# A change to a kernel

A Trainium2 kernel in Tile for eight cores. Each change is traced through the code before it is run; then its result is given, and at the end why.

## The inputs

From the reference program:

~~~python
kernel_name = 'mk_conv_preact_d2_conv_nchw512_r2_324dd7'
~~~

The reference program's inputs, by name, type and shape, before any split over the cores:

~~~text
x: bfloat16 [4, 256, 32, 32]
L0_conv_h_qkv_w: bfloat16 [256, 384]
L0_conv_h_proj_w: bfloat16 [128, 128]
L0_conv_h_proj_b: bfloat16 [128]
L0_conv_l_q_w: bfloat16 [256, 128]
L0_conv_l_kv_w: bfloat16 [256, 256]
L0_conv_l_proj_w: bfloat16 [128, 128]
L0_conv_l_proj_b: bfloat16 [128]
L1_conv_weight: bfloat16 [256, 256, 3, 3]
L1_conv_bias: bfloat16 [256]
L1_conv_mask_weight: bfloat16 [256]
L1_conv_filter: bfloat16 [256, 1]
~~~

## The kernel

This version passes the check below. Lines that stand in the diff are not repeated here, as marked.

~~~python
import numpy as np
import ml_dtypes
from concourse import mybir, bass
from concourse.libnrt import logical_to_physical_core_id, PhysicalAddress
from concourse.kernels.custom_comms.operand import get_peer_info
F32 = mybir.dt.float32
BF = mybir.dt.bfloat16
ALU = mybir.AluOpType
ACT = mybir.ActivationFunctionType
AX = mybir.AxisListType
SCALE = 32 ** (-0.5)
MAGIC = 12582912.0
PXY, IX, FL, NT = 0, 50, 66, 68
def input_shard_spec():
    return {
        "x": (("core_a", "core_b"), None, None, None),
        "L1_conv_weight": (("core_a", "core_b", "hbm"), None, None, None),
    }
def _core_table():
    t = np.zeros((2, NT), np.float32)
    for h in range(2):
# ... lines 22 to 28 stand in the diff
def _const_bf():
    hsel = np.zeros((128, 4), np.float32)
    for p in range(128):
        hsel[p, p // 32] = 1.0
    return np.concatenate([np.eye(128, dtype=np.float32), hsel], 1).astype(ml_dtypes.bfloat16)
def _const_f32():
    g = np.zeros((128, 128), np.float32)
    for p in range(128):
        g[p, (p // 8) * 8:(p // 8) * 8 + 8] = 1.0 / 8192
    return g
def _peer(arm, r):
    base = int(arm.logical) - int(arm.logical) % 8
    return get_peer_info(arm.pa, PhysicalAddress.from_phys(logical_to_physical_core_id(base + r)))
def _to(p):
    return dict(pid=p.peer_pid, routing_id=p.peer_routing_id, dma_engine_mask=p.peer_dma_mask)
def kernel(tc, ins, outs):
# ... lines 45 to 50 stand in the diff
    with tc.sbuf_pool(name="sb", bufs=1) as sb, \
            tc.psum_pool(name="pbig", bufs=2) as pbig, \
            tc.psum_pool(name="pmm", bufs=2) as pmm, \
            tc.psum_pool(name="pcv", bufs=2) as pcv:
        def mm():
            return pmm.tile([128, 512], F32, name="mm")
        def cv():
            return pcv.tile([128, 512], F32, name="cv")
        wt_mine = sb.tile([128, 576], BF, name="wt_mine")
        wt = sb.tile([128, 8, 576], BF, name="wt")
        msg = [sb.tile([128, 70], F32, name=f"msg{i}") for i in range(2)]
# ... lines 62 to 102 stand in the diff
            nc.vector.memset(kz[:], 0.0)
# ... lines 104 to 124 stand in the diff
            me = sb.tile([128, 2, 2], F32, name="me")
            p2 = [sb.tile([128, 16, 16], F32, name=f"p2_{ct}") for ct in range(2)]
            for ct in range(2):
                p1 = sb.tile([128, 16, 32], F32, name=f"p1_{ct}")
                v = xf[ct][:].rearrange("p (a t c) -> p a t c", t=2, c=32)
                nc.vector.tensor_tensor(out=p1[:], in0=v[:, :, 0], in1=v[:, :, 1], op=ALU.add)
                w = p1[:].rearrange("p a (b t) -> p a b t", t=2)
                nc.vector.scalar_tensor_tensor(out=p2[ct][:], in0=w[:, :, :, 0], scalar=1.0, in1=w[:, :, :, 1],
# ... lines 133 to 138 stand in the diff
            nc.vector.tensor_copy(out=gm[:], in_=gps[:, 0:4].rearrange("p (a b) -> p a b", b=2))
            rs = sb.tile([128, 2], F32, name="rs")
            nb = sb.tile([128, 2], F32, name="nb")
            nc.vector.tensor_tensor(out=rs[:], in0=gm[:, :, 0], in1=gm[:, :, 0], op=ALU.mult)
            nc.vector.tensor_tensor(out=rs[:], in0=rs[:], in1=gm[:, :, 1], op=ALU.subtract)
            rstd(rs[:], rs[:])
# ... lines 145 to 150 stand in the diff
                return ap.rearrange("p (a r c) -> p r a c", r=2, c=32)
            for ct in range(2):
                nc.vector.tensor_scalar(out=pn[ct][:], in0=p2[ct][:].rearrange("p a b -> p (a b)"), scalar1=rs4[:, ct:ct + 1],
                                        scalar2=nb[:, ct:ct + 1], op0=ALU.mult, op1=ALU.add)
            nc.scalar.activation(out=xn[1][:].rearrange("p (r a c) -> p r a c", r=2, c=32), in_=par(xo[1][:]),
                                 func=ACT.Identity, scale=rs[:, 1:2], bias=nb[:, 1:2])
            nc.vector.tensor_scalar(out=xn[0][:].rearrange("p (r a c) -> p r a c", r=2, c=32), in0=par(xo[0][:]),
                                    scalar1=rs[:, 0:1], scalar2=nb[:, 0:1], op0=ALU.mult, op1=ALU.add)
            xnv = [xn[ct][:].rearrange("p (r w c) -> p r c w", r=2, c=2) for ct in range(2)]
            kps = mm()
            for ct in range(2):
                nc.tensor.matmul(kps[:, 0:256], lhsT=wkv[:, ct, 0:128], rhs=pn[ct][:], start=ct == 0, stop=ct == 1)
# ... lines 163 to 174 stand in the diff
                    for b in range(2):
                        for i in range(2):
                            h, blk = pr * 2 + i, b2 * 2 + b
                            nc.tensor.matmul(sps[:, i * 512 + b * 256:i * 512 + (b + 1) * 256],
# ... lines 179 to 186 stand in the diff
                for blk in range(4):
                    nc.tensor.matmul(nt[c:c + 64, blk * 128:(blk + 1) * 128], lhsT=nmxw[:, blk, c:c + 64], rhs=ident,
                                     start=True, stop=True)
                nc.scalar.copy(out=qa[pr][c:c + 64], in_=nt[c:c + 64])
            pt = sb.tile([128, 2, 4, 512], BF, name="pt")
            def probs(pr):
                for kb in range(2):
                    tps = pbig.tile([128, 1024], F32, name="big")
                    for i in range(2):
                        nc.tensor.matmul(tps[:, i * 512:(i + 1) * 512], lhsT=kz[:, pr * 2 + i, kb * 128:(kb + 1) * 128],
# ... lines 197 to 254 stand in the diff
            hs = sb.tile([128, 4, 4], F32, name="hs")
            scv = scp[:, 0:64].rearrange("p (n m h) -> p n m h", n=4, m=4)
# ... lines 257 to 333 stand in the diff
                nc.vector.scalar_tensor_tensor(out=nv[:], in0=g[:, 0:1], scalar=g[:, 0:1], in1=g[:, 1:2], op0=ALU.mult, op1=ALU.subtract)
                r = sb.tile([128, 1], F32, name=f"r{ct}")
                n_ = sb.tile([128, 1], F32, name=f"n{ct}")
# ... lines 337 to 343 stand in the diff
                nc.vector.tensor_scalar(out=z[:, 0:1], in0=z[:, 0:1], scalar1=r[:], scalar2=1e-9, op0=ALU.mult, op1=ALU.max)
                nc.vector.reciprocal(out=z[:, 0:1], in_=z[:, 0:1])
                mu = sb.tile([128, 2], F32, name=f"mu{ct}")
                nc.vector.tensor_scalar(out=mu[:], in0=z[:, 2:4], scalar1=r[:], scalar2=z[:, 0:1], op0=ALU.mult, op1=ALU.mult)
                nc.vector.tensor_scalar(out=mu[:], in0=mu[:], scalar1=1.0, scalar2=32.0, op0=ALU.max, op1=ALU.min)
                nc.vector.tensor_scalar(out=mu[:], in0=mu[:], scalar1=MAGIC, scalar2=MAGIC, op0=ALU.add, op1=ALU.subtract)
                nc.vector.tensor_scalar(out=ab[ct][:, 0:18], in0=tab[:, 0:18], scalar1=mu[:, 0:1], scalar2=None, op0=ALU.subtract)
                nc.vector.tensor_scalar(out=ab[ct][:, 18:50], in0=tab[:, 18:50], scalar1=mu[:, 1:2], scalar2=None, op0=ALU.subtract)
                nc.vector.scalar_tensor_tensor(out=ab[ct][:], in0=ab[ct][:], scalar=-1.0, in1=ab[ct][:], op0=ALU.mult, op1=ALU.max)
                nc.vector.tensor_scalar(out=ab[ct][:], in0=ab[ct][:], scalar1=nmw[:, ct:ct + 1], scalar2=0.5, op0=ALU.mult, op1=ALU.add)
            mk = [sb.tile([128, 18, 32], F32, name=f"mk{ct}") for ct in range(2)]
            pm = [sb.tile([128, 18, 32], BF, name=f"pm{ct}") for ct in range(2)]
            def apply(ct, lo_, hi):
                n = hi - lo_
                nc.vector.tensor_tensor(out=mk[ct][:, lo_:hi], in0=ab[ct][:, lo_:hi].unsqueeze(2).to_broadcast([128, n, 32]),
                                        in1=ab[ct][:, 18:50].unsqueeze(1).to_broadcast([128, n, 32]), op=ALU.add)
                nc.vector.scalar_tensor_tensor(out=pm[ct][:, lo_:hi].rearrange("p q c -> p (q c)"),
                                               in0=mk[ct][:, lo_:hi].rearrange("p q c -> p (q c)"), scalar=-1.0,
                                               in1=gx[ct][:, lo_ * 32:hi * 32], op0=ALU.max, op1=ALU.mult)
                if lo_ == 0:
                    nc.vector.scalar_tensor_tensor(out=xr[ct][:, 0:18:17, 1:33], in0=pm[ct][:, 0:2], scalar=0.0,
# ... lines 365 to 383 stand in the diff
                for t in range(9):
                    nc.tensor.matmul(cvp[o][:, ph * 512:ph * 512 + 256].rearrange("p (r c) -> p r c", c=32),
# ... lines 386 to 418 stand in the diff
~~~

## The check

Each version is built for the chip and then run in the instruction-level simulator with its race detector on. The run must end, and the outputs must be finite and agree with the reference within bounds. A version can fail by a data race, a semaphore race, a deadlock, NaN or inf, wrong values, a read of memory that it has not written, or a refusal by the build. The simulator fills memory that was never written with NaN and refuses most reads of bytes that still belong to an earlier tile. Tile gives a tile its slot at its first write; tiles of one tag take their slots in the order in which the code first writes them, while other ready work may be reordered; a deadlock over slots is found when the kernel is built.

## Change 1, to the kernel above

~~~diff
--- before.py
+++ after.py
@@ -22,7 +22,7 @@
         own = h * 16 + np.arange(16) + 1
         t[h, 0:18] = np.concatenate([[own[0] - 1, own[-1] + 1], own])
         t[h, 18:50] = np.arange(32) + 1
-        t[h, IX:IX + 16] = own
+        t[h, IX:IX + 16] = np.concatenate([own[0::2], own[1::2]])
         t[h, FL] = float(h == 1)
         t[h, FL + 1] = float(h == 0)
     return t
@@ -45,6 +45,8 @@
     nc = tc.nc
     x, out = ins["x"], outs[0]
     POOL = [mybir.EngineType.Pool]
+    STORE = POOL + [mybir.EngineType.SP, mybir.EngineType.Activation]
+    ORDERED = {mybir.EngineType.Pool, mybir.EngineType.PE, mybir.EngineType.Activation, mybir.EngineType.DVE, mybir.EngineType.SP}
     bfc = nc.inline_tensor(_const_bf())
     f32c = nc.inline_tensor(_const_f32())
     ctab = nc.inline_tensor(_core_table())
@@ -62,41 +64,43 @@
         xe = [sb.tile([128, 582], F32, name=f"xe{i}") for i in range(2)]
         recv = [sb.tile([128, 2, 8, 256], BF, name=f"recv{i}") for i in range(2)]
         with tc.collective(replica_groups=[list(range(8))],
-                           shared_outs=[wt[:]] + [t[:, 0:70] for t in xe] + [t[:] for t in recv], sems=11) as cc:
+                           shared_outs=[wt[:]] + [t[:, 0:70] for t in xe] + [t[:] for t in recv], sems=11) as cc, \
+                tc.manual_schedule(engines=ORDERED):
             xf = [sb.tile([128, 1024], BF, name=f"xf{i}") for i in range(2)]
             for ct, q in ((0, nc.sync), (1, nc.scalar)):
                 q.dma_start(out=xf[ct][:], in_=x[0, ct * 128:(ct + 1) * 128].rearrange("c h w -> c (h w)"))
+            nc.scalar.preload_act_table_set("natural_log_exp_and_others")
+            gmat = sb.tile([128, 128], F32, name="gmat")
+            nc.sync.dma_start(out=gmat[:], in_=f32c[:])
             half = nc.sync.partition_id() % 2
             cbf = sb.tile([128, 132], BF, name="cbf")
-            nc.scalar.dma_start(out=cbf[:], in_=bfc[:])
+            nc.gpsimd.dma_start(out=cbf[:], in_=bfc[:])
             ident, hsel = cbf[:, 0:128], cbf[:, 128:132]
-            gmat = sb.tile([128, 128], F32, name="gmat")
-            nc.scalar.dma_start(out=gmat[:], in_=f32c[:])
-            nc.scalar.preload_act_table_set("natural_log_exp_and_others")
             wkv = sb.tile([128, 2, 256], BF, name="wkv")
-            nc.sync.dma_start(out=wkv[:], in_=ins["L0_conv_l_kv_w"].rearrange("(t p) c -> p t c", p=128))
+            nc.scalar.dma_start(out=wkv[:], in_=ins["L0_conv_l_kv_w"].rearrange("(t p) c -> p t c", p=128))
             xo = [sb.tile([128, 512], BF, name=f"xo{i}") for i in range(2)]
             for ct in range(2):
                 nc.sync.dma_start(out=xo[ct][:].rearrange("p (r c) -> p r c", c=32),
                                   in_=x[0, ct * 128:(ct + 1) * 128, bass.ds(half * 16, 16), :])
             wlq = sb.tile([128, 2, 128], BF, name="wlq")
-            nc.sync.dma_start(out=wlq[:], in_=ins["L0_conv_l_q_w"].rearrange("(t p) c -> p t c", p=128))
+            nc.scalar.dma_start(out=wlq[:], in_=ins["L0_conv_l_q_w"].rearrange("(t p) c -> p t c", p=128))
+            whq = sb.tile([128, 2, 384], BF, name="whq")
+            nc.sync.dma_start(out=whq[:], in_=ins["L0_conv_h_qkv_w"].rearrange("(t p) c -> p t c", p=128))
             cw = sb.tile([32, 2304], BF, name="cw")
             nc.gpsimd.dma_start(out=cw[:], in_=ins["L1_conv_weight"].rearrange("o i a b -> o (i a b)"))
-            whq = sb.tile([128, 2, 384], BF, name="whq")
-            nc.sync.dma_start(out=whq[:], in_=ins["L0_conv_h_qkv_w"].rearrange("(t p) c -> p t c", p=128))
             tab = sb.tile([128, NT], F32, name="tab")
             nc.sync.dma_start(out=tab[:], in_=ctab[bass.ds(half, 1), :].to_broadcast([128, NT]))
             wlp = sb.tile([128, 128], BF, name="wlp")
             nc.sync.dma_start(out=wlp[:], in_=ins["L0_conv_l_proj_w"][:, :])
-            small = sb.tile([128, 8], BF, name="small")
-            for k, nm in ((4, "L1_conv_mask_weight"), (2, "L1_conv_bias")):
+            whp = sb.tile([128, 128], BF, name="whp")
+            nc.sync.dma_start(out=whp[:], in_=ins["L0_conv_h_proj_w"].rearrange("(h d) c -> d h c", h=4))
+            brow = sb.tile([1, 2, 128], BF, name="brow")
+            nc.sync.dma_start(out=brow[:, 0, :], in_=ins["L0_conv_h_proj_b"].rearrange("(o p) -> o p", o=1))
+            nc.sync.dma_start(out=brow[:, 1, :], in_=ins["L0_conv_l_proj_b"].rearrange("(o p) -> o p", o=1))
+            small = sb.tile([128, 6], BF, name="small")
+            for k, nm in ((2, "L1_conv_mask_weight"), (0, "L1_conv_bias")):
                 nc.gpsimd.dma_start(out=small[:, k:k + 2], in_=ins[nm].rearrange("(t p) -> p t", p=128))
-            nc.gpsimd.dma_start(out=small[:, 6:8], in_=ins["L1_conv_filter"].rearrange("(t p) o -> p (t o)", p=128))
-            nc.gpsimd.dma_start(out=small[:, 0:1], in_=ins["L0_conv_h_proj_b"].rearrange("(p o) -> p o", o=1))
-            nc.gpsimd.dma_start(out=small[:, 1:2], in_=ins["L0_conv_l_proj_b"].rearrange("(p o) -> p o", o=1))
-            whp = sb.tile([128, 128], BF, name="whp")
-            nc.gpsimd.dma_start(out=whp[:], in_=ins["L0_conv_h_proj_w"].rearrange("(h d) c -> d h c", h=4))
+            nc.gpsimd.dma_start(out=small[:, 4:6], in_=ins["L1_conv_filter"].rearrange("(t p) o -> p (t o)", p=128))
             warm = sb.tile([128, 512], BF, name="warm")
             nc.vector.memset(warm[:], 0.0)
             kz = sb.tile([128, 4, 256], BF, name="kz")
@@ -104,21 +108,16 @@
             for h in range(4):
                 p = (h * 32 + 64) % 128
                 nc.vector.memset(kz[p:p + 1, h, :], 1.0)
-            vz = sb.tile([128, 2, 640], BF, name="vz")
-            nc.vector.memset(vz[:], 0.0)
-            for o in (64, 256):
-                nc.vector.memset(vz[:, :, o:o + 320].rearrange("p k (h c) -> p k h c", c=160)[:, :, :, 0:32], 1.0)
-            nmxw = sb.tile([128, 4, 128], BF, name="nmxw")
-            nc.vector.memset(nmxw[:], 0.0)
             xr = [sb.tile([128, 18, 34], BF, name=f"xr{i}") for i in range(2)]
             for ct in range(2):
                 nc.vector.memset(xr[ct][:, :, 0:34:33], 0.0)
-                nc.vector.memset(msg[ct][:, 3:4], 0.0)
             eps = sb.tile([128, 1], F32, name="eps")
             nc.vector.memset(eps[:], 1e-5)
             wm = pbig.tile([128, 1024], F32, name="big")
-            for k in range(10):
-                nc.tensor.matmul(wm[:, 0:512], lhsT=warm[:, 0:128], rhs=warm[:], start=True, stop=True)
+            def heat(n):
+                for k in range(n):
+                    nc.tensor.matmul(wm[:, 0:512], lhsT=warm[:, 0:128], rhs=warm[:], start=True, stop=True)
+            heat(10)
             def rstd(dst, nv):
                 nc.scalar.activation(out=dst, in_=nv, func=ACT.Ln, bias=eps[:], scale=-1.0)
                 nc.scalar.activation(out=dst, in_=dst, func=ACT.Exp, scale=-0.5)
@@ -133,6 +132,10 @@
                                                op0=ALU.mult, op1=ALU.add, accum_out=me[:, ct, 0:1])
                 sq = sb.tile([128, 1024], BF, name="sq")
                 nc.scalar.activation(out=sq[:], in_=xf[ct][:], func=ACT.Square, accum_out=me[:, ct, 1:2])
+            nmxw = sb.tile([128, 4, 128], BF, name="nmxw")
+            nc.vector.memset(nmxw[:], 0.0)
+            onesw = sb.tile([128, 512], BF, name="onesw")
+            nc.vector.memset(onesw[:], 1.0)
             gps = mm()
             nc.tensor.matmul(gps[:, 0:4], lhsT=gmat[:], rhs=me[:].rearrange("p a b -> p (a b)"), start=True, stop=True)
             gm = sb.tile([128, 2, 2], F32, name="gm")
@@ -145,6 +148,13 @@
             rs4 = sb.tile([128, 2], F32, name="rs4")
             nc.vector.scalar_tensor_tensor(out=nb[:], in0=gm[:, :, 0], scalar=-1.0, in1=rs[:], op0=ALU.mult, op1=ALU.mult)
             nc.vector.tensor_scalar(out=rs4[:], in0=rs[:], scalar1=0.25, scalar2=None, op0=ALU.mult)
+            wps = cv()
+            wpb = wps[:].bitcast(BF)
+            cwv = cw[:].rearrange("o (i t) -> o i t", t=9)
+            for ct in range(2):
+                for t in range(9):
+                    nc.tensor.transpose(wpb[:, (ct * 9 + t) * 32:(ct * 9 + t + 1) * 32],
+                                        cwv[:, ct * 128:(ct + 1) * 128, t], cbf[0:32, 0:32])
             pn = [sb.tile([128, 256], BF, name=f"pn{i}") for i in range(2)]
             xn = [sb.tile([128, 512], BF, name=f"xn{i}") for i in range(2)]
             def par(ap):
@@ -163,12 +173,21 @@
             qps = mm()
             for ct in range(2):
                 nc.tensor.matmul(qps[:], lhsT=wlq[:, ct], rhs=xn[ct][:], start=ct == 0, stop=ct == 1)
-            for h in range(4):
-                e_ = nc.vector.tensor_copy if h < 2 else nc.scalar.copy
-                e_(out=kz[h * 32:(h + 1) * 32, h, :], in_=kps[h * 32:(h + 1) * 32, 0:256])
+            nc.scalar.copy(out=wt_mine[:], in_=wpb[:, 0:576])
+            def kcopy(eng, h):
+                eng(out=kz[h * 32:(h + 1) * 32, h, :], in_=kps[h * 32:(h + 1) * 32, 0:256])
             qa = [sb.tile([128, 512], BF, name=f"qa{i}") for i in range(2)]
-            nc.vector.tensor_copy(out=qa[0][0:64], in_=qps[0:64])
-            nc.scalar.copy(out=qa[1][64:128], in_=qps[64:128])
+            kcopy(nc.vector.tensor_copy, 1)
+            kcopy(nc.scalar.copy, 0)
+            nc.vector.tensor_copy(out=qa[1][64:128], in_=qps[64:128])
+            nc.scalar.copy(out=qa[0][0:64], in_=qps[0:64])
+            qs = sb.tile([128, 512], BF, name="qs")
+            ks = sb.tile([128, 512], BF, name="ks")
+            def hproj(j, dst):
+                ps = cv()
+                for ct in range(2):
+                    nc.tensor.matmul(ps[:], lhsT=whq[:, ct, j * 128:(j + 1) * 128], rhs=xnv[ct], start=ct == 0, stop=ct == 1)
+                nc.scalar.copy(out=dst[:], in_=ps[:])
             def maxima(pr):
                 for b2 in range(2):
                     sps = pbig.tile([128, 1024], F32, name="big")
@@ -179,8 +198,10 @@
                                              lhsT=qa[pr][h * 32:(h + 1) * 32, blk * 128:(blk + 1) * 128],
                                              rhs=kz[h * 32:(h + 1) * 32, h, :], start=True, stop=True)
                     c = (pr * 64 + 64) % 128
+                    yield
                     nc.vector.tensor_reduce(out=nmxw[:, b2 * 2:b2 * 2 + 2, c:c + 64:32].rearrange("p b i -> p i b"),
                                             in_=sps[:].rearrange("p (i b k) -> p i b k", i=2, b=2), axis=AX.X, op=ALU.max, negate=True)
+                    yield
             def maxima_t(pr):
                 c = (pr * 64 + 64) % 128
                 nt = mm()
@@ -197,58 +218,39 @@
                                          rhs=qa[pr][:], start=True, stop=True)
                     nc.scalar.activation(out=pt[:, kb, pr * 2:pr * 2 + 2, :].rearrange("p h c -> p (h c)"), in_=tps[:],
                                          func=ACT.Exp, scale=SCALE)
-            rl = sb.tile([128, 512], F32, name="rl")
-            los = sb.tile([128, 512], BF, name="los")
-            def mix(pr):
-                lo = mm()
-                for i in range(2):
-                    for kb in range(2):
-                        h = pr * 2 + i
-                        nc.tensor.matmul(lo[:], lhsT=vz[:, kb, h * 128:(h + 1) * 128], rhs=pt[:, kb, h],
-                                         start=i == 0 and kb == 0, stop=i == 1 and kb == 1)
-                v, d = pr * 64, (pr * 64 + 64) % 128
-                nc.scalar.activation(out=rl[d:d + 64], in_=lo[d:d + 64], func=ACT.Ln)
-                return lo
-            def mix2(pr, lo):
-                v, d = pr * 64, (pr * 64 + 64) % 128
-                rx = sb.tile([128, 512], F32, name=f"rx{pr}")
-                nc.scalar.activation(out=rx[v:v + 64], in_=rl[d:d + 64], func=ACT.Exp, scale=-1.0)
-                nc.vector.tensor_tensor(out=los[v:v + 64], in0=lo[v:v + 64], in1=rx[v:v + 64], op=ALU.mult)
-            maxima(0)
-            qs = sb.tile([128, 512], BF, name="qs")
-            ks = sb.tile([128, 512], BF, name="ks")
-            for j, dst in ((0, qs), (1, ks)):
-                ps = cv()
-                for ct in range(2):
-                    nc.tensor.matmul(ps[:], lhsT=whq[:, ct, j * 128:(j + 1) * 128], rhs=xnv[ct], start=ct == 0, stop=ct == 1)
-                nc.scalar.copy(out=dst[:], in_=ps[:])
-            maxima_t(0)
+            m0, m1 = maxima(0), maxima(1)
+            next(m0)
+            hproj(0, qs)
+            hproj(1, ks)
+            next(m0)
+            next(m0)
+            kcopy(nc.scalar.copy, 2)
+            kcopy(nc.scalar.copy, 3)
             prod = sb.tile([128, 4, 4, 128], BF, name="prod")
             nc.vector.tensor_tensor(out=prod[:], in0=qs[:].rearrange("p (n w) -> p n w", n=4).unsqueeze(2).to_broadcast([128, 4, 4, 128]),
                                     in1=ks[:].rearrange("p (m w) -> p m w", m=4).unsqueeze(1).to_broadcast([128, 4, 4, 128]), op=ALU.mult)
-            maxima(1)
-            probs(0)
+            next(m0)
+            next(m1)
+            scp = cv()
+            for n in range(4):
+                for m in range(4):
+                    nc.tensor.matmul(scp[:, (n * 4 + m) * 4:(n * 4 + m) * 4 + 4], lhsT=prod[:, n, m], rhs=hsel, start=True, stop=True)
+            ps = cv()
+            for n in range(4):
+                for ct in range(2):
+                    nc.tensor.matmul(ps[:, n * 128:(n + 1) * 128], lhsT=xnv[ct][:, n // 2, n % 2],
+                                     rhs=whq[:, ct, 256:384], start=ct == 0, stop=ct == 1)
+            vs = sb.tile([128, 4, 128], BF, name="vs")
+            nc.scalar.copy(out=vs[:].rearrange("p m (d h) -> p m d h", h=4),
+                           in_=ps[:].rearrange("p (m h d) -> p m d h", m=4, h=4))
+            maxima_t(0)
             vps = cv()
             for kb in range(2):
                 for ct in range(2):
                     nc.tensor.matmul(vps[:, kb * 128:(kb + 1) * 128], lhsT=pn[ct][:, kb * 128:(kb + 1) * 128],
                                      rhs=wkv[:, ct, 128:256], start=ct == 0, stop=ct == 1)
-            nc.vector.tensor_copy(out=vz[:].rearrange("p k (h c) -> p k h c", c=160)[:, :, :, 0:32],
-                                  in_=vps[:, 0:256].rearrange("p (k h d) -> p k h d", k=2, h=4))
-            vs = sb.tile([128, 4, 128], BF, name="vs")
-            ps = cv()
-            for n in range(4):
-                for ct in range(2):
-                    nc.tensor.matmul(ps[:, n * 128:(n + 1) * 128], lhsT=xnv[ct][:, n // 2, n % 2],
-                                     rhs=whq[:, ct, 256:384], start=ct == 0, stop=ct == 1)
-            nc.scalar.copy(out=vs[:].rearrange("p m (d h) -> p m d h", h=4),
-                           in_=ps[:].rearrange("p (m h d) -> p m d h", m=4, h=4))
-            scp = cv()
-            for n in range(4):
-                for m in range(4):
-                    nc.tensor.matmul(scp[:, (n * 4 + m) * 4:(n * 4 + m) * 4 + 4], lhsT=prod[:, n, m], rhs=hsel, start=True, stop=True)
-            maxima_t(1)
-            probs(1)
+            vl = sb.tile([128, 2, 128], BF, name="vl")
+            nc.scalar.copy(out=vl[:].rearrange("p k c -> p (k c)"), in_=vps[:, 0:256])
             hm = sb.tile([128, 4, 4], F32, name="hm")
             e = sb.tile([128, 4, 4, 4], F32, name="e")
             a = sb.tile([128, 4, 4, 4], BF, name="a")
@@ -257,77 +259,86 @@
             nc.vector.tensor_reduce(out=hm[:], in_=scv.rearrange("p n m h -> p n h m"), axis=AX.X, op=ALU.max)
             nc.vector.tensor_tensor(out=e[:], in0=scv, in1=hm[:].unsqueeze(2).to_broadcast([128, 4, 4, 4]), op=ALU.subtract)
             nc.scalar.activation(out=e[:], in_=e[:], func=ACT.Exp, scale=SCALE)
+            next(m1)
+            next(m1)
+            probs(0)
             nc.vector.tensor_reduce(out=hs[:], in_=e[:].rearrange("p n m h -> p n h m"), axis=AX.X, op=ALU.add)
             nc.vector.reciprocal(out=hs[:], in_=hs[:])
             nc.vector.tensor_tensor(out=a[:], in0=e[:], in1=hs[:].unsqueeze(2).to_broadcast([128, 4, 4, 4]), op=ALU.mult)
             pv = [sb.tile([128, 4, 128], BF, name=f"pv{n}") for n in range(4)]
             htp = cv()
             htv = htp[:].rearrange("p (r w c) -> p r c w", r=2, c=2)
+            next(m1)
             for n in range(4):
                 nc.vector.tensor_tensor(out=pv[n][:].rearrange("p m (d h) -> p m d h", h=4),
                                         in0=vs[:].rearrange("p m (d h) -> p m d h", h=4),
                                         in1=a[:, n].unsqueeze(2).to_broadcast([128, 4, 32, 4]), op=ALU.mult)
+            maxima_t(1)
+            for n in range(4):
                 for m in range(4):
                     nc.tensor.matmul(htv[:, n // 2, n % 2], lhsT=pv[n][:, m], rhs=ident, start=m == 0, stop=m == 3)
             hts = sb.tile([128, 512], BF, name="hts")
             nc.scalar.copy(out=hts[:], in_=htp[:])
+            def project(ct, ps, w, act):
+                nc.tensor.matmul(ps[:], lhsT=brow[:, ct, :], rhs=onesw[0:1, :], start=True, stop=False)
+                nc.tensor.matmul(ps[:], lhsT=ident, rhs=par(xo[ct][:]), start=False, stop=False)
+                nc.tensor.matmul(ps[:], lhsT=w[:], rhs=act[:], start=False, stop=True)
+            own = [xe[ct][:, 70:582].rearrange("p (q c) -> p q c", c=32) for ct in range(2)]
+            def moments(ct, ps):
+                v = ps[:].rearrange("p (q c) -> p q c", c=32)
+                scr = sb.tile([128, 3, 16, 32], BF, name=f"scr{ct}")
+                nc.scalar.activation(out=own[ct].rearrange("p (a r) c -> p r a c", r=2), in_=v.rearrange("p (r a) c -> p r a c", r=2),
+                                     func=ACT.Identity, accum_out=msg[ct][:, 0:1])
+                nc.gpsimd.tensor_copy(out=msg[ct][:, 6:38], in_=own[ct][:, 15, :])
+                nc.gpsimd.tensor_copy(out=msg[ct][:, 38:70], in_=own[ct][:, 0, :])
+                nc.vector.scalar_tensor_tensor(out=scr[:, 1], in0=v, scalar=1.0, in1=tab[:, IX:IX + 16].unsqueeze(2).to_broadcast([128, 16, 32]),
+                                               op0=ALU.mult, op1=ALU.mult, accum_out=msg[ct][:, 2:3])
+                nc.vector.scalar_tensor_tensor(out=scr[:, 2], in0=v, scalar=1.0, in1=tab[:, 18:50].unsqueeze(1).to_broadcast([128, 16, 32]),
+                                               op0=ALU.mult, op1=ALU.mult, accum_out=msg[ct][:, 3:4])
+                nc.scalar.activation(out=scr[:, 0], in_=v, func=ACT.Square, accum_out=msg[ct][:, 1:2])
+            def exchange(ct):
+                for arm in tc.SwitchCoreId(POOL, n=128):
+                    p = _peer(arm, (int(arm.logical) % 8) ^ 1)
+                    cc.remote_dma(xe[ct][:, 0:70], msg[ct][:], remote_sem=cc.sems[1 + ct], **_to(p))
+                    cc.wait_inc(cc.sems[1 + ct], bin(p.peer_dma_mask).count("1"), acquire=[xe[ct][:, 0:70]])
             hpp = cv()
-            nc.tensor.matmul(hpp[:], lhsT=whp[:], rhs=hts[:], start=True, stop=True)
-            lo0 = mix(0)
-            lo1 = mix(1)
-            wps = pbig.tile([128, 1024], F32, name="big")
-            wpb = wps[:].bitcast(BF)
-            cwv = cw[:].rearrange("o (i t) -> o i t", t=9)
-            for ct in range(2):
-                for t in range(9):
-                    nc.tensor.transpose(wpb[:, (ct * 9 + t) * 32:(ct * 9 + t + 1) * 32],
-                                        cwv[:, ct * 128:(ct + 1) * 128, t], cbf[0:32, 0:32])
-            nc.scalar.copy(out=wt_mine[:], in_=wpb[:, 0:576])
+            project(0, hpp, whp, hts)
+            moments(0, hpp)
             winc = cc.remote_dma_broadcast_einops(wt[:], wt_mine[:], remote_sem=cc.sems[0], repeat="R p f -> S p R f")
             cc.wait_inc(cc.sems[0], winc, acquire=[wt[:]])
-            smf = sb.tile([128, 8], F32, name="smf")
+            smf = sb.tile([128, 6], F32, name="smf")
             nc.gpsimd.tensor_copy(out=smf[:], in_=small[:])
             nmw = sb.tile([128, 2], F32, name="nmw")
-            nc.gpsimd.tensor_scalar(out=nmw[:], in0=smf[:, 6:8], scalar1=1.0, scalar2=-2.0 / 31, op0=ALU.is_equal, op1=ALU.mult)
-            nc.gpsimd.tensor_tensor(out=nmw[:], in0=nmw[:], in1=smf[:, 4:6], op=ALU.mult)
+            nc.gpsimd.tensor_scalar(out=nmw[:], in0=smf[:, 4:6], scalar1=1.0, scalar2=-2.0 / 31, op0=ALU.is_equal, op1=ALU.mult)
+            nc.gpsimd.tensor_tensor(out=nmw[:], in0=nmw[:], in1=smf[:, 2:4], op=ALU.mult)
             wc = sb.tile([128, 2, 2, 9, 128], BF, name="wc")
             wr = wt[:].rearrange("p (h r) (c t o) -> p c h t r o", h=2, c=2, t=9)
             def reorder(ct):
                 for o in range(2):
                     for r in range(4):
                         nc.gpsimd.tensor_copy(out=wc[:, ct, o, :, r * 32:(r + 1) * 32], in_=wr[:, ct, o, :, r, :])
+            probs(1)
+            exchange(0)
+            lo, dn = mm(), mm()
+            for h in range(4):
+                for kb in range(2):
+                    nc.tensor.matmul(lo[h * 32:(h + 1) * 32], lhsT=vl[:, kb, h * 32:(h + 1) * 32], rhs=pt[:, kb, h], start=kb == 0, stop=kb == 1)
+            for h in range(4):
+                for kb in range(2):
+                    nc.tensor.matmul(dn[h * 32:(h + 1) * 32], lhsT=onesw[:, 0:32], rhs=pt[:, kb, h], start=kb == 0, stop=kb == 1)
+            rl = sb.tile([128, 512], F32, name="rl")
+            los = sb.tile([128, 512], BF, name="los")
+            nc.scalar.activation(out=rl[:], in_=dn[:], func=ACT.Ln)
+            nc.scalar.activation(out=rl[:], in_=rl[:], func=ACT.Exp, scale=-1.0)
             reorder(0)
-            own = [xe[ct][:, 70:582].rearrange("p (q c) -> p q c", c=32) for ct in range(2)]
-            def residual(ct, ps):
-                xv = xo[ct][:].rearrange("p (q c) -> p q c", c=32)
-                for r in range(2):
-                    nc.vector.scalar_tensor_tensor(out=own[ct][:, r:16:2, :], in0=ps[:, r * 256:(r + 1) * 256].rearrange("p (a c) -> p a c", c=32),
-                                                   scalar=smf[:, ct:ct + 1], in1=xv[:, r:16:2, :], op0=ALU.add, op1=ALU.add,
-                                                   accum_out=msg[ct][:, 2 * r:2 * r + 1] if r == 0 else msg[ct][:, 2:3])
-            def moments(ct):
-                nc.gpsimd.tensor_copy(out=msg[ct][:, 6:38], in_=own[ct][:, 15, :])
-                nc.gpsimd.tensor_copy(out=msg[ct][:, 38:70], in_=own[ct][:, 0, :])
-                scr = sb.tile([128, 3, 16, 32], BF, name=f"scr{ct}")
-                nc.scalar.activation(out=scr[:, 0], in_=own[ct], func=ACT.Square, accum_out=msg[ct][:, 1:2])
-                nc.vector.scalar_tensor_tensor(out=scr[:, 1], in0=own[ct], scalar=1.0, in1=tab[:, IX:IX + 16].unsqueeze(2).to_broadcast([128, 16, 32]),
-                                               op0=ALU.mult, op1=ALU.mult, accum_out=msg[ct][:, 4:5])
-                nc.vector.scalar_tensor_tensor(out=scr[:, 2], in0=own[ct], scalar=1.0, in1=tab[:, 18:50].unsqueeze(1).to_broadcast([128, 16, 32]),
-                                               op0=ALU.mult, op1=ALU.mult, accum_out=msg[ct][:, 5:6])
-            def exchange(ct):
-                for arm in tc.SwitchCoreId(POOL, n=128):
-                    p = _peer(arm, (int(arm.logical) % 8) ^ 1)
-                    cc.remote_dma(xe[ct][:, 0:70], msg[ct][:], remote_sem=cc.sems[1 + ct], **_to(p))
-                    cc.wait_inc(cc.sems[1 + ct], bin(p.peer_dma_mask).count("1"), acquire=[xe[ct][:, 0:70]])
             gx = [sb.tile([128, 576], F32, name=f"gx{ct}") for ct in range(2)]
             ab = [sb.tile([128, 50], F32, name=f"ab{ct}") for ct in range(2)]
             def mask(ct):
-                gp = mm()
+                gp = cv()
                 for k, src in enumerate((msg[ct], xe[ct])):
-                    for j in range(2):
-                        nc.tensor.matmul(gp[:, 0:2], lhsT=gmat[:], rhs=src[:, 2 * j:2 * j + 2], start=k + j == 0, stop=k + j == 2)
-                s = sb.tile([128, 6], F32, name=f"s{ct}")
-                nc.vector.tensor_tensor(out=s[:], in0=msg[ct][:, 0:6], in1=xe[ct][:, 0:6], op=ALU.add)
-                nc.vector.tensor_tensor(out=s[:, 0:1], in0=s[:, 0:1], in1=s[:, 2:3], op=ALU.add)
+                    nc.tensor.matmul(gp[:, 0:2], lhsT=gmat[:], rhs=src[:, 0:2], start=k == 0, stop=k == 1)
+                s = sb.tile([128, 4], F32, name=f"s{ct}")
+                nc.vector.tensor_tensor(out=s[:], in0=msg[ct][:, 0:4], in1=xe[ct][:, 0:4], op=ALU.add)
                 g = sb.tile([128, 2], F32, name=f"g{ct}")
                 nc.vector.tensor_scalar(out=g[:], in0=gp[:, 0:2], scalar1=1.0, scalar2=None, op0=ALU.mult)
                 nv = sb.tile([128, 1], F32, name=f"nv{ct}")
@@ -337,7 +348,7 @@
                 rstd(r[:], nv[:])
                 z = sb.tile([128, 4], F32, name=f"z{ct}")
                 nc.vector.scalar_tensor_tensor(out=z[:, 0:1], in0=g[:, 0:1], scalar=-1024.0, in1=s[:, 0:1], op0=ALU.mult, op1=ALU.add)
-                nc.vector.scalar_tensor_tensor(out=z[:, 2:4], in0=g[:, 0:1].to_broadcast([128, 2]), scalar=-16896.0, in1=s[:, 4:6],
+                nc.vector.scalar_tensor_tensor(out=z[:, 2:4], in0=g[:, 0:1].to_broadcast([128, 2]), scalar=-16896.0, in1=s[:, 2:4],
                                                op0=ALU.mult, op1=ALU.add)
                 nc.vector.scalar_tensor_tensor(out=n_[:], in0=g[:, 0:1], scalar=-1.0, in1=r[:], op0=ALU.mult, op1=ALU.mult)
                 nc.scalar.activation(out=gx[ct][:], in_=xe[ct][:, 6:582], func=ACT.Identity, scale=r[:], bias=n_[:])
@@ -365,19 +376,6 @@
                                                    in1=tab[:, FL:FL + 2].unsqueeze(2).to_broadcast([128, 2, 32]), op0=ALU.max, op1=ALU.mult)
                     lo_ = 2
                 nc.vector.tensor_scalar(out=xr[ct][:, lo_ - 1:hi - 1, 1:33], in0=pm[ct][:, lo_:hi], scalar1=0.0, scalar2=None, op0=ALU.max)
-            residual(0, hpp)
-            moments(0)
-            exchange(0)
-            mix2(0, lo0)
-            mix2(1, lo1)
-            lpp = mm()
-            nc.tensor.matmul(lpp[:], lhsT=wlp[:], rhs=los[:], start=True, stop=True)
-            residual(1, lpp)
-            moments(1)
-            exchange(1)
-            mask(0)
-            apply(0, 0, 18)
-            reorder(1)
             cvp = [pbig.tile([128, 1024], F32, name="big") for o in range(2)]
             def conv(ct, o, ph):
                 r0, n = ph * 8, 8
@@ -386,33 +384,43 @@
                                      lhsT=wc[:, ct, o, t],
                                      rhs=xr[ct][:, r0 + t // 3:r0 + t // 3 + n, t % 3:t % 3 + 32],
                                      start=ct == 0 and t == 0, stop=ct == 1 and t == 8)
-            for ph in range(2):
-                conv(0, 0, ph)
+            mask(0)
+            nc.vector.tensor_tensor(out=los[:], in0=lo[:], in1=rl[:], op=ALU.mult)
+            lpp = mm()
+            project(1, lpp, wlp, los)
+            apply(0, 0, 18)
+            moments(1, lpp)
+            exchange(1)
+            reorder(1)
+            conv(0, 0, 0)
+            conv(0, 1, 0)
+            conv(0, 0, 1)
             mask(1)
-            for ph in range(2):
-                conv(0, 1, ph)
+            conv(0, 1, 1)
             apply(1, 0, 11)
             fin = sb.tile([128, 2, 2, 256], BF, name="fin")
+            pieces = [(ph, o) for ph in range(2) for o in range(2)]
             for ph in range(2):
                 for o in range(2):
                     conv(1, o, ph)
                 if ph == 0:
                     apply(1, 11, 18)
                 for o in range(2):
-                    nc.vector.scalar_tensor_tensor(out=fin[:, o, ph], in0=cvp[o][:, ph * 512:ph * 512 + 256], scalar=smf[:, 2 + o:3 + o],
+                    nc.vector.scalar_tensor_tensor(out=fin[:, o, ph], in0=cvp[o][:, ph * 512:ph * 512 + 256], scalar=smf[:, o:o + 1],
                                                    in1=xe[o][:, 70 + ph * 256:70 + (ph + 1) * 256], op0=ALU.add, op1=ALU.add)
-                    k = 3 + (ph * 2 + o) * 2
-                    for arm in tc.SwitchCoreId(POOL + [mybir.EngineType.SP, mybir.EngineType.Activation], n=128):
+                    for arm in tc.SwitchCoreId(POOL, n=128):
                         r = int(arm.logical) % 8
-                        cc.remote_dma(recv[o][:, ph, r], fin[:, o, ph], remote_sem=cc.sems[k + r // 4], **_to(_peer(arm, 0)))
-                        if r == 0:
-                            for g in range(2):
-                                n = 0
-                                for s_ in range(4 * g, 4 * g + 4):
-                                    src = PhysicalAddress.from_phys(logical_to_physical_core_id(int(arm.logical) + s_))
-                                    n += bin(get_peer_info(src, arm.pa).peer_dma_mask).count("1")
-                                cc.wait_inc(cc.sems[k + g], n, acquire=[recv[o][:, ph, 4 * g:4 * g + 4]])
-                                e_ = nc.sync if g == 0 else nc.scalar
-                                for b in range(2 * g, 2 * g + 2):
-                                    e_.dma_start(out=out[b, o * 128:(o + 1) * 128].rearrange("c (h r) w -> c h (r w)", h=2)[:, :, ph * 256:(ph + 1) * 256],
-                                                 in_=recv[o][:, ph, 2 * b:2 * b + 2])
+                        cc.remote_dma(recv[o][:, ph, r], fin[:, o, ph], remote_sem=cc.sems[3 + (ph * 2 + o) * 2 + r // 4], **_to(_peer(arm, 0)))
+            for arm in tc.SwitchCoreId(STORE, n=128):
+                if int(arm.logical) % 8 == 0:
+                    for ph, o in pieces:
+                        for g in range(2):
+                            n = 0
+                            for s_ in range(4 * g, 4 * g + 4):
+                                src = PhysicalAddress.from_phys(logical_to_physical_core_id(int(arm.logical) + s_))
+                                n += bin(get_peer_info(src, arm.pa).peer_dma_mask).count("1")
+                            cc.wait_inc(cc.sems[3 + (ph * 2 + o) * 2 + g], n, acquire=[recv[o][:, ph, 4 * g:4 * g + 4]])
+                            e_ = nc.sync if g == 0 else nc.scalar
+                            for b in range(2 * g, 2 * g + 2):
+                                e_.dma_start(out=out[b, o * 128:(o + 1) * 128].rearrange("c (h r) w -> c h (r w)", h=2)[:, :, ph * 256:(ph + 1) * 256],
+                                             in_=recv[o][:, ph, 2 * b:2 * b + 2])
~~~

### Trace

1. The diff, hunk by hunk.
 - `_core_table`: the `IX` columns become even own rows, then odd own rows.
 - `STORE` and `ORDERED` are added, and `tc.manual_schedule(engines=ORDERED)` wraps the body.
 - DMAs move between queues. `brow` [1,2,128] is new, and `small` shrinks to 6 columns.
 - `vz` and the memset of `msg[ct][:, 3:4]` are removed. `nmxw` moves later, and `onesw` [128,512] is added.
 - The weight transposes move from a `big` tile to `cv()`.
 - `kcopy`, `hproj` and a generator `maxima` reorder the attention code.
 - `mix` becomes `lo` and `dn` in tag `mm`, with a new `vl`.
 - `residual` becomes `project`, and `moments` reads PSUM.
 - `mask` uses `cv()` and fewer columns.
 - The receive waits and stores move to one final switch.

2. Table order. `v` views `ps` as 16 rows in the order (r a), so position r*8+a is own row 2a+r. The table gives own[0::2] for positions 0..7 and own[1::2] for 8..15. Position 0 is row 0, position 9 is row 3 and position 15 is row 15. The activation writes `own[ct].rearrange("p (a r) c -> p r a c", r=2)` from the same order, so values and weights agree.

3. Do the generator calls add up? `maxima` yields after the matmuls and after the reduce, twice, which makes four stops. `m0` gets one call, then two, then one. `m1` gets one, then two, then one. Each is advanced four times, so the last reduces are issued and no StopIteration arises. Heads 2 and 3 of `kz` are copied before `next(m1)` issues their matmuls, and `qa[1][64:128]` is copied earlier still.

4. Can tag `big` (two slots) lock with engines held in order? First writes run wm, A0, A1, B0, B1, tps0, tps1, two more tps, and two cvp. B1 needs A1 reduced, and DVE does that before B0's reduce. tps1 of `probs(0)` needs tps0's Exp done or B1 reduced, which DVE issues only after the `hs`, reciprocal and `a` operations. Those need the Exp of `e`, which ACT issues before the Exps of `probs(0)`. No cycle forms. The cvp tiles follow the Exps of `probs(1)`.

5. Tag `mm` runs gps, kps, qps, nt0, nt1, lo, dn, lpp. kps leaves after `kcopy(nc.scalar.copy, 3)`, which ACT issues before the nt0 copy. lpp can use the slot of dn, which the Ln frees. Tag `cv` runs wps, q, k, scp, v, vps, htp, hpp, gp0, gp1. scp stays until `e` is subtracted, while v and vps leave behind ACT copies. htp needs a slot that scp, v or vps has left, and none of the three depends on htp. gp0 follows the `hts` copy and gp1 can follow `moments(0)`. This closes without a wait in a ring.

6. PE legality. The transposes fill 18*32 = 576 bf16 columns, 1152 bytes, inside one 2 KiB bank, in even aligned runs. `lo[h * 32:(h + 1) * 32]` starts at partitions 0, 32, 64 and 96. The Trainium skill's PSUM page states that `first_mm` clears the bank only on the quadrants written, so four heads in one bank keep separate groups. All heads use K=128, so different row tiles do not meet. `project` opens with K=1 from `brow` and `onesw[0:1, :]`, then adds identity times `par(xo)` and the projection over the same 512 columns, with one start and one stop.

7. Attention values. `vl` holds head h at columns h*32, and `dn` multiplies by ones, giving each head's denominator on its own 32 partitions. `rl` is exp(-ln(dn)), and `los` is `lo` times `rl` over all 128 rows. `onesw` is memset before either use. `brow[:, 0]` is the h bias and `brow[:, 1]` the l bias, matching ct 0 and ct 1.

8. Renumbered `small`: bias at 0:2, mask weight at 2:4, filter at 4:6. `nmw` compares 4:6 and multiplies by 2:4, and the final add uses `smf[:, o:o + 1]`. These agree.

9. Moments columns. Column 0 is the sum, 1 the square sum, 2 the row moment and 3 the column moment. `gp` uses `src[:, 0:2]`, `s` adds 0:4, and `z[:, 2:4]` takes `s[:, 2:4]`. Dropping the memset of column 3 is harmless because `accum_out=msg[ct][:, 3:4]` writes it.

10. Which bytes of `msg` does the exchange read? The tile is still `[128, 70]` and the send is `cc.remote_dma(xe[ct][:, 0:70], msg[ct][:], ...)`, all 70 columns. The writers are now columns 0, 1, 2 and 3, the copy into 6:38 and the copy into 38:70. That makes 4 + 32 + 32 = 68 columns. Before the change, columns 4 and 5 held the two moments. Does any line still write `msg[ct][:, 4:6]`? The former memset covered only column 3, and both former writers are gone. Columns 4 and 5, 8 bytes on each of 128 partitions, are never written.

11. Where do those bytes go? They land in the peer's `xe[ct][:, 4:6]`. `mask` reads `xe` at 0:2, 0:4 and 6:582, and the residual reads from 70. No arithmetic consumes them, so output NaN does not follow. The transfer itself nevertheless reads unwritten SBUF, on every core and for both ct.

12. Exchange and final receives. Pool issues the weight broadcast before waiting on it, and all cores run the same order. `exchange(0)` precedes `reorder(0)`, and `mask(0)` needs only that exchange. The final switch waits on semaphores 3 to 10, each fed by four senders to one piece and waited once. `recv` has a distinct region per sender, and the stores follow each wait's `acquire`.

13. Convolution. `cvp[o][:, ph * 512:...]` gives each (o, ph) its own bank, so the reordered conv calls keep four separate groups. `apply(1, 0, 11)` writes xr rows 0 to 9 and 17, enough for phase 0, and the later apply supplies the rest.

14. Weighing. Slots, orders, values and semaphores close. The one open fault is step 10, the send of all 70 columns with 4 and 5 unwritten, met on every schedule at `exchange(0)`. The check lists a read of unwritten memory as a failure. The remaining doubt is whether a transfer whose bytes nobody consumes is caught. The forecast is a failure on the unwritten read.

Verdict before the run: it reads memory that it has not written, or goes out of bounds (chance of passing: 32 in 100).

### Result

The version read memory that it had not written, or went out of bounds.

~~~text
concourse.bass_interp.WorkerFailure: Worker process crashed during simulation: 3 (exit code 1), 5 (exit code 1), 7 (exit code 1), 8 (exit code 1)
Worker 3 raised RuntimeError: Attempt to read data for sbuf tensor msg0_111 (id: 8) accessed memory that's partially uninitialized
(The other workers' errors are in this exception's `raised`, and on stderr.)
~~~

## Trying a fix

Step 10 found it: the message's partially uninitialized msg0 (id 8) is `msg[0]`, sent whole by `exchange(0)` while columns 4 and 5 of its 70 have no writer. A zero write of `msg[ct][:, 4:6]` for both ct fills them and keeps the layout.

~~~diff
--- before.py
+++ after.py
@@ -112,4 +112,5 @@
             for ct in range(2):
                 nc.vector.memset(xr[ct][:, :, 0:34:33], 0.0)
+                nc.vector.memset(msg[ct][:, 4:6], 0.0)
             eps = sb.tile([128, 1], F32, name="eps")
             nc.vector.memset(eps[:], 1e-5)
~~~

With columns 0 to 3, 4:6, 6:38 and 38:70 written, both sends read only written bytes, and no printed line computes with columns 4 and 5. The memset stands early in the DVE order, takes no new space and touches bytes no other line writes. The remaining risk is a fault later in the kernel, since the workers stopped at the first exchange: a race in the reordered sends and receives, or a wrong value in the attention or mask. Chance of passing: 82 in 100.

The patched version passed the check.

The pass confirms that the unwritten columns were the fault and that it hid no second one that the check catches; the patched version was not run on a chip. The patch cures it with two small writes and keeps two padding columns, which a 68-column layout would remove. The forecast's "the workers stopped at the first exchange" is shown for worker 3 alone; the others' errors are not printed.

## Why change 1 failed

The check can fail a version by a read of unwritten bytes, and its run applied that to a send whose bytes nobody uses.

On a chip the stale 8 bytes per partition would land in the peer's `xe[ct][:, 4:6]`, which `mask` skips (0:2, 0:4, 6:582), as does the final add from 70. By the code, only the checker objects. In the kernel before the change, the lines writing columns 4 and 5 protected the same send.

The trace in hindsight. The forecast was right, by the right cause. Step 10 decided it, and step 11, which found no consumer for the bytes, is borne out by the code.

The result settles the doubt left in step 14: a transfer whose bytes nobody uses is still caught. The patched version keeps the reordering and passes, which agrees with steps 4, 5 and 12, where no fault was found.

To carry over. When a change renumbers the columns of a tile that is sent whole, add up the columns still written under that name and compare the sum with the width sent, whether or not the receiver uses the gap.
